# A change to a kernel

A Trainium2 kernel in Tile for eight cores. Each change is traced through the code before it is run; then its result is given, and at the end why.

## The inputs

From the reference program:

~~~python
kernel_name = 'mk_seq_postln_d1_jaxref_r4_25c299'
_drawn_inputs = setup_float32
def setup_float32(seed: int=0):
    np.random.seed(seed)
    _w = jnp.asarray
    def _L0_attn_setup():
        import jax, jax.numpy as jnp
        import numpy as np
        EPS = 1.1920929e-07
        NUM_HEADS = 16
        SOFTCAP = 50.0
        def rms_norm(x):
            return x * jax.lax.rsqrt(jnp.mean(x * x, axis=-1, keepdims=True) + EPS)
        key = jax.random.key(0)
        ks = jax.random.split(key, 5)
        B, S, D = (2, 512, 256)
        x = jax.random.normal(ks[0], (B, S, D), dtype=jnp.float32)
        w_q = jax.random.normal(ks[1], (D, D), dtype=jnp.float32) * 0.02
        w_k = jax.random.normal(ks[2], (D, D), dtype=jnp.float32) * 0.02
        w_v = jax.random.normal(ks[3], (D, D), dtype=jnp.float32) * 0.02
        w_o = jax.random.normal(ks[4], (D, D), dtype=jnp.float32) * 0.02
        return {'x': x, 'w_q': w_q, 'w_k': w_k, 'w_v': w_v, 'w_o': w_o}
    _L0_attn_in = _L0_attn_setup()
    def _L0_ffn_setup():
        import jax, jax.numpy as jnp
        import numpy as np
        EMB = 256
        FF = 4 * EMB
        def _ternary(w):
            scale = jnp.maximum(jnp.mean(jnp.abs(w)), 1e-08)
            w_t = jnp.clip(jnp.round(w / scale), -1.0, 1.0)
            return w + jax.lax.stop_gradient(w_t - w)
        key = jax.random.key(0)
        kx, k1, k2, kb1, kb2 = jax.random.split(key, 5)
        x = jax.random.normal(kx, (4, 512, EMB), dtype=jnp.float32)
        lim1 = 1.0 / np.sqrt(EMB)
        lim2 = 1.0 / np.sqrt(FF)
        W1 = jax.random.uniform(k1, (FF, EMB), jnp.float32, -lim1, lim1)
        b1 = jax.random.uniform(kb1, (FF,), jnp.float32, -lim1, lim1)
        W2 = jax.random.uniform(k2, (EMB, FF), jnp.float32, -lim2, lim2)
        b2 = jax.random.uniform(kb2, (EMB,), jnp.float32, -lim2, lim2)
        return {'x': x, 'W1': W1, 'b1': b1, 'W2': W2, 'b2': b2}
    _L0_ffn_in = _L0_ffn_setup()
    _d = {'L0_attn_x': _L0_attn_in['x'], 'L0_attn_w_q': _L0_attn_in['w_q'], 'L0_attn_w_k': _L0_attn_in['w_k'], 'L0_attn_w_v': _L0_attn_in['w_v'], 'L0_attn_w_o': _L0_attn_in['w_o'], 'L0_ffn_W1': _L0_ffn_in['W1'], 'L0_ffn_b1': _L0_ffn_in['b1'], 'L0_ffn_W2': _L0_ffn_in['W2'], 'L0_ffn_b2': _L0_ffn_in['b2']}
    _x0 = _d['L0_attn_x']
    _d['L0_attn_x'] = jax.random.normal(jax.random.fold_in(jax.random.key(0), 1), (4, 1024, 256), dtype=_x0.dtype)
    del _x0
    return _d
def setup_float32(seed=0):
    import zlib
    import numpy as np
    out = dict(_drawn_inputs(seed))
    spreads = {}
    factors = {'L0_attn_w_q': 5.643,
     'L0_attn_w_k': 5.554,
     'L0_attn_w_v': 4.208,
     'L0_attn_w_o': 4.227,
     'L0_ffn_b1': 23.418,
     'L0_ffn_b2': 64.0}
    for name, (base, spread) in spreads.items():
        noise = np.random.default_rng([zlib.crc32(name.encode()), seed]).standard_normal(out[name].shape)
        drawn = base * np.exp(spread * noise) if base else spread * noise
        out[name] = jnp.asarray(drawn.astype(out[name].dtype))
    for name, factor in factors.items():
        out[name] = (out[name] * factor).astype(out[name].dtype)
    return out
def setup_inputs():
    return {k: jnp.asarray(v).astype(jnp.bfloat16) for k, v in setup_float32(0).items()}
~~~

## The kernel

This version passes the check below. Parts that the changes do not touch are left out, as marked.

~~~python
import math
import numpy as np
import ml_dtypes
import concourse.bass as bass
import concourse.tile as tile
from concourse import mybir
from concourse.libnrt import logical_to_physical_core_id, PhysicalAddress
from concourse.replica_groups import get_dma_mask_from_physical
BF = mybir.dt.bfloat16
F32 = mybir.dt.float32
F16 = mybir.dt.float16
ALU = mybir.AluOpType
ACT = mybir.ActivationFunctionType
AX = mybir.AxisListType
S = 1024
D = 256
NQ = 512
EPS_RMS = 1.1920929e-07
EPS_LN = 1e-5
CAP = 50.0
SHIFT = 4.0
LIMIT = 0.0
FF = 1024
ORDER = (0, 1, 2, 3)
def input_shard_spec():
    return {"L0_attn_x": (("core_a", "core_b"), None, None)}
def _consts():
    p = np.arange(128)
    b16 = (p[:, None] // 16 == p[None, :] // 16) / 16.0
    sel = np.zeros((4, 128, 128))
    for j in range(4):
        for i in range(16):
            for e in range(2):
                sel[e, 32 * j + i, 32 * j + 16 * e + i] = 1
                sel[2 + e, 32 * j + 16 + i, 32 * j + 16 * e + i] = 1
    i = np.arange(32)
    seen = [np.concatenate([2 * i[None, :] + r >= (p % 64)[:, None]] + 2 * [64 + 2 * i[None, :] + r >= p[:, None]], axis=1)
            for r in range(2)]
    par = np.zeros((128, 2))
    par[:, 0] = (p // 16) % 2 == 0
    par[:, 1] = (p // 16) % 2 == 1
    b = np.concatenate([b16, *seen, sel[0], sel[1], sel[2], sel[3]], axis=1)
    hide = np.concatenate([-4.0 * (np.arange(256)[None, :] > 2 * p[:, None] + r) for r in range(2)], axis=1)
    return b.astype(ml_dtypes.bfloat16), par.astype(np.float32), hide.astype(ml_dtypes.bfloat16)
def _plan(t):
    full = []
    for c in range(t):
        for j in range(4):
            bank = []
            for i in range(4):
                e, kb = divmod(4 * c + i, 2 * t)
                bank.append((e, kb, 128 * i, 0, 128, False))
            full.append((j, bank))
    diag = []
    for j in range(4):
        bank = [(e, 2 * t, 64 * e, 64, 64, False) for e in range(2)]
        for u in range(2):
            at, q = 128 + 96 * u, 64 * u
            for e in range(2):
                bank.append((e, 2 * t + u, at, q, 32, True))
            for e in range(2):
                bank.append((e, 2 * t + u, at + 32 + 32 * e, q + 32, 32, False))
        diag.append((j, bank))
    groups = [(512, full[i:i + 2]) for i in range(0, len(full), 2)]
    return groups + [(320, diag[0:2]), (320, diag[2:4])]
def kernel(tc, ins, outs):
# ... lines 67 to 70 left out
    par_r = pid % 2
# ... lines 72 to 76 left out
    with ExitStack() as ctx, tc.manual_schedule():
        cst = ctx.enter_context(tc.sbuf_pool(name="cst", bufs=1))
        big = ctx.enter_context(tc.sbuf_pool(name="big", bufs=1))
        wk = ctx.enter_context(tc.sbuf_pool(name="wk", bufs=2))
        ident_t = cst.tile([128, 128], BF, name="ident_t")
        warm = cst.tile([128, 512], BF, name="warm")
        eps_r = cst.tile([128, 1], F32, name="eps_r")
        shift = cst.tile([128, 1], F32, name="shift")
        mhalf = cst.tile([128, 1], F32, name="mhalf")
        junk = cst.tile([128, 1], F32, name="junk")
# ... lines 87 to 91 left out
        ident = ident_t[:]
        c_b = cst.tile([128, 832], BF, name="c_b")
        c_p = cst.tile([128, 2], F32, name="c_p")
        c_h = cst.tile([128, 256], BF, name="c_h")
        b16 = c_b[:, 0:128]
        xb = big.tile([128, 8, D], BF, name="xb")
        xv = x[0].rearrange("(k p) d -> p k d", p=128)
        wq = big.tile([128, 2, D], BF, name="wq")
        wkk = big.tile([128, 2, D], BF, name="wkk")
        wv = big.tile([128, 2, D], BF, name="wv")
        wo = big.tile([128, 2, D], BF, name="wo")
        w1tn = big.tile([128, 2, 2048], BF, name="w1tn")
        w1 = w1tn[:, 0, :].rearrange("p (t d) -> p t d", t=8)
        w2 = big.tile([128, 2, FF], BF, name="w2")
        xq = big.tile([128, 4, D], BF, name="xq")
# ... lines 107 to 119 left out
        b1 = cst.tile([128, FF], BF, name="b1")
        b1c = cst.tile([8, 128], BF, name="b1c")
        b1T = cst.tile([128, 8], F32, name="b1T")
        b2 = cst.tile([128, D], BF, name="b2")
        ones_f = cst.tile([128, 128], F32, name="ones_f")
        ones_r = cst.tile([128, 256], BF, name="ones_r")
        vaug = big.tile([128, 8, 16, 32], BF, name="vaug")
        vlow = big.tile([128, 8, 16, 32], BF, name="vlow")
# ... lines 128 to 137 left out
        recv = [big.tile([128, 8, D], BF, name=f"recv{t}") for t in range(4)]
        cc = ctx.enter_context(tc.collective(
            replica_groups=[list(range(8))], shared_outs=[r[:] for r in recv], sems=4))
        xT = big.tile([128, 2, S], BF, name="xT")
        wqT = big.tile([128, 2, D], BF, name="wqT")
        wkT = big.tile([128, 2, D], BF, name="wkT")
        wvT = big.tile([128, 2, D], BF, name="wvT")
        woT = big.tile([128, 2, D], BF, name="woT")
        kT = big.tile([128, 2, S], BF, name="kT")
        qf = big.tile([128, 2, NQ], BF, name="qf")
        qx = [big.tile([128, 2, NQ], BF, name=f"qx{e}") for e in range(2)]
        kz = big.tile([128, 2, 8, 128], BF, name="kz")
        msk = cst.tile([128, 96], BF, name="msk")
        low = cst.tile([128, 96], F16, name="low")
        with tc.psum_pool(name="pro", bufs=1) as pro, tc.sbuf_pool(name="prow", bufs=3) as prow:
            def bank(dt, cols, tag="bank", bufs=6):
                return pro.tile([128, cols], dt, name=tag, tag=tag, bufs=bufs)
            def transpose_w(w, wT, tag="bank", bufs=6):
                ps = bank(BF, 1024, tag, bufs)
                for t in range(2):
                    for kt in range(2):
                        nc.tensor.transpose(ps[:, kt * 256 + t * 128: kt * 256 + t * 128 + 128],
                                            w[:, t, kt * 128:(kt + 1) * 128], ident)
                nc.vector.tensor_copy(out=wT[:], in_=ps[:, 0:512].rearrange("p (k d) -> p k d", k=2))
            def transpose_x(half):
                for kt in range(2):
                    ps = bank(BF, 1024)
                    for bk in range(4):
                        nc.tensor.transpose(ps[:, bk * 128:(bk + 1) * 128], xb[:, half * 4 + bk, kt * 128:(kt + 1) * 128], ident)
                    nc.vector.tensor_copy(out=xT[:, kt, half * 512:(half + 1) * 512], in_=ps[:, 0:512])
            wps = bank(F32, 512)
            for _ in range(5):
                nc.tensor.matmul(wps[:], warm[:, 0:128], warm[:], start=True, stop=True)
            transpose_w(wkk, wkT)
            transpose_x(0)
            xTq = xT[:].rearrange("p k (i two) -> p k i two", two=2)
            def project(u):
                kind, T, half = u["kind"], u["T"], u["half"]
                ps = u["ps"] = bank(F32, 512, u["tag"], u["bufs"])
                for kt in range(2):
                    if kind == "k":
                        nc.tensor.matmul(ps[:], wkT[:, kt, T * 128:(T + 1) * 128], xT[:, kt, half * 512:(half + 1) * 512],
                                         start=kt == 0, stop=kt == 1)
                if kind == "q":
                    for Tq in range(2):
                        for kt in range(2):
                            rhs = xTq[:, kt, half * 256:(half + 1) * 256, bass.ds(par_r, 1)].rearrange("p i o -> p (i o)")
                            nc.tensor.matmul(ps[:, 256 * Tq:256 * Tq + 256], wqT[:, kt, Tq * 128:(Tq + 1) * 128], rhs,
                                             start=kt == 0, stop=kt == 1)
                u["sq"] = prow.tile([128, 512], BF, name="sq")
                nc.scalar.activation(out=u["sq"][:], in_=ps[:], func=ACT.Square)
            def norm(u):
                kind, T, half, ps = u["kind"], u["T"], u["half"], u["ps"]
                ms = bank(F32, 512, u["tag"], u["bufs"])
                nc.tensor.matmul(ms[:], b16, u["sq"][:], start=True, stop=True)
                rs = prow.tile([128, 512], F32, name="rs")
                nc.scalar.activation(out=rs[:], in_=ms[:], func=ACT.Abs_reciprocal_sqrt, bias=eps_r[:])
                if kind == "k":
                    dst = kT[:, T, half * 512:(half + 1) * 512]
                    nc.vector.tensor_tensor(out=dst, in0=ps[:], in1=rs[:], op=ALU.mult)
                    eng = nc.vector if (T, half) == (0, 0) else nc.gpsimd
                    low = dst.rearrange("p (k c) -> p k c", c=128)[:, :, 0:64]
                    for e in range(2):
                        eng.tensor_scalar(out=kz[:, T, 4 * half:4 * half + 4, 64 * e:64 * e + 64], in0=low,
                                          scalar1=c_p[:, e:e + 1], scalar2=None, op0=ALU.mult)
                else:
                    dst = qf[:, :, half * 256:(half + 1) * 256]
                    nc.vector.tensor_tensor(out=dst, in0=ps[:].rearrange("p (t i) -> p t i", t=2),
                                            in1=rs[:].rearrange("p (t i) -> p t i", t=2), op=ALU.mult)
                    for e in range(2):
                        nc.vector.tensor_scalar(out=qx[e][:, :, half * 256:(half + 1) * 256], in0=dst,
                                                scalar1=c_p[:, e:e + 1], scalar2=None, op0=ALU.mult)
            units = [dict(kind=k, T=T, half=h, tag="bank", bufs=6)
                     for h in range(2) for k, T in (("k", 0), ("k", 1), ("q", 0))]
            units[-1].update(tag="late", bufs=2)
            project(units[0])
            project(units[1])
            transpose_w(wq, wqT)
            transpose_x(1)
            norm(units[0])
            project(units[2])
            norm(units[1])
            project(units[3])
            norm(units[2])
            project(units[4])
            nc.vector.tensor_copy(
                out=msk[:].unsqueeze(1),
                in_=c_b[:, 128:320].rearrange("p (two i) -> p two i", two=2)[:, bass.ds(par_r, 1), :])
            norm(units[3])
            project(units[5])
            norm(units[4])
            transpose_w(wv, wvT)
            norm(units[5])
        psum = ctx.enter_context(tc.psum_pool(name="ps", bufs=1, reuse_waits="tile"))
        w1T = big.tile([128, 2, FF], BF, name="w1T")
        w2T = big.tile([128, 8, D], BF, name="w2T")
        def values(kb2):
            ps = psum.tile([128, 512], F32, name="v", tag="m", bufs=2)
            for u in range(2):
                kb = kb2 * 2 + u
                for kt in range(2):
                    nc.tensor.matmul(ps[:, u * 256:(u + 1) * 256], xT[:, kt, kb * 128:(kb + 1) * 128],
                                     wvT[:, kt, :], start=kt == 0, stop=kt == 1)
            nc.vector.tensor_copy(out=vaug[:, kb2 * 2:kb2 * 2 + 2, :, 0:16],
                                  in_=ps[:].rearrange("p (u h i) -> p u h i", u=2, h=16))
            for e in range(2):
                nc.gpsimd.tensor_copy(
                    out=vlow[64 * e:64 * e + 64, 2 * kb2:2 * kb2 + 2].rearrange("p k (h e) i -> p k h e i", e=2)[:, :, :, e, :],
                    in_=vaug[0:64, 2 * kb2:2 * kb2 + 2].rearrange("p k (h e) i -> p k h e i", e=2)[:, :, :, e, :])
        def wo_weights():
            ps = psum.tile([128, 1024], BF, name="m", tag="m", bufs=2)
            for t in range(2):
                for kt in range(2):
                    nc.tensor.transpose(ps[:, kt * 256 + t * 128: kt * 256 + t * 128 + 128],
                                        wo[:, t, kt * 128:(kt + 1) * 128], ident)
            nc.tensor.transpose(ps[:, 512:520], b1c[:], ident[0:8, 0:8])
            nc.vector.tensor_copy(out=woT[:], in_=ps[:, 0:512].rearrange("p (k d) -> p k d", k=2))
            nc.vector.tensor_copy(out=b1T[:], in_=ps[:, 512:520])
        def ternary(w, tn, nm):
            flat = w.rearrange("p a b -> p (a b)")
            sums = cst.tile([128, 4], F32, name=f"sum{nm}")
            tot = cst.tile([128, 1], F32, name=f"tot{nm}")
            thr = cst.tile([128, 3], F32, name=f"thr{nm}")
            def absolute(pc):
                nc.vector.tensor_reduce(out=sums[:, pc:pc + 1], in_=flat[:, pc * 512:(pc + 1) * 512], axis=AX.X, op=ALU.add,
                                        apply_absolute_value=True)
            def total():
                nc.vector.tensor_reduce(out=tot[:], in_=sums[:], axis=AX.X, op=ALU.add)
            def threshold():
                pt = psum.tile([128, 512], F32, name="m", tag="m", bufs=2)
                nc.tensor.matmul(pt[:, 0:1], ones_f[:], tot[:], start=True, stop=True)
                nc.vector.tensor_scalar(out=thr[:, 0:1], in0=pt[:, 0:1], scalar1=1.0 / (FF * D), scalar2=1e-8, op0=ALU.mult, op1=ALU.max)
                nc.vector.tensor_scalar(out=thr[:, 1:2], in0=thr[:, 0:1], scalar1=0.5, scalar2=None, op0=ALU.mult)
                nc.vector.tensor_scalar(out=thr[:, 2:3], in0=thr[:, 0:1], scalar1=-0.5, scalar2=None, op0=ALU.mult)
            def cut(pc):
                sl = slice(pc * 512, (pc + 1) * 512)
                neg = wk.tile([128, 512], BF, name="neg")
                nc.vector.tensor_scalar(out=neg[:], in0=flat[:, sl], scalar1=thr[:, 2:3], scalar2=None, op0=ALU.is_lt)
                nc.vector.scalar_tensor_tensor(out=tn[:, sl], in0=flat[:, sl], scalar=thr[:, 1:2], in1=neg[:],
                                               op0=ALU.is_gt, op1=ALU.subtract)
            return absolute, total, threshold, cut
        def w1_transpose(t1, kt):
            t1v = t1.rearrange("p (t d) -> p t d", t=8)
            ps = psum.tile([128, 1024], BF, name="m", tag="m", bufs=2)
            for ft in range(8):
                nc.tensor.transpose(ps[:, ft * 128:(ft + 1) * 128], t1v[:, ft, kt * 128:(kt + 1) * 128], ident)
            nc.vector.tensor_copy(out=w1T[:, kt, :], in_=ps[:])
        def w2_transpose(t2, f4):
            t2v = t2.rearrange("p (t f) -> p t f", t=2)
            ps = psum.tile([128, 1024], BF, name="m", tag="m", bufs=2)
            for u in range(4):
                for ot in range(2):
                    nc.tensor.transpose(ps[:, u * 256 + ot * 128:u * 256 + ot * 128 + 128],
                                        t2v[:, ot, (f4 * 4 + u) * 128:(f4 * 4 + u + 1) * 128], ident)
            nc.vector.tensor_copy(out=w2T[:, f4 * 4:(f4 + 1) * 4, :], in_=ps[:].rearrange("p (u d) -> p u d", u=4))
# ... lines 293 to 295 left out
        def make_tile(t):
# ... lines 297 to 303 left out
            c.yT = [big.tile([128, 2, 128], BF, name=f"yT{t}{T}") for T in range(2)]
            c.zT = wk.tile([128, 2, 128], BF, name="zT", bufs=4)
            c.h = wk.tile([128, 8, 128], F32, name="h", bufs=3) if t != ORDER[-1] else None
            c.hT = wk.tile([128, 8, 128], BF, name="hT", bufs=4)
# ... lines 308 to 312 left out
        def scores(g):
            sc = g.sc = psum.tile([128, 2, 512], F32, name="sc", tag="sc", bufs=2)
            for i in range(len(g.banks[0][1])):
                for b, (j, bank) in enumerate(g.banks):
                    e, kb, col, q0, w, shared = bank[i]
                    q0 += 128 * g.c.t
                    if shared and e:
                        continue
                    keys = kz[32 * j:32 * j + 32, g.T, kb, :] if shared else kT[32 * j:32 * j + 32, g.T, kb * 128:(kb + 1) * 128]
                    rhs = qf if shared else qx[e]
                    nc.tensor.matmul(sc[:, b, col:col + w], keys, rhs[32 * j:32 * j + 32, g.T, q0:q0 + w], start=True, stop=True)
        def tanh(g, st):
            if st.th is None:
                st.th = wk.tile([128, 3072], F16, name="th", bufs=3)
            n = g.cols * len(g.banks)
            g.at = st.size
            st.size += n
            nc.scalar.activation(out=st.th[:, g.at:g.at + n].rearrange("p (b w) -> p b w", w=g.cols),
                                 in_=g.sc[:, 0:len(g.banks), 0:g.cols], func=ACT.Tanh, scale=1.0 / (4.0 * CAP))
            if st is steps[-1]:
                v = st.th[:, g.at:g.at + n].rearrange("p (b w) -> p b w", w=g.cols)
                v = v[:, :, 128:320].rearrange("p b (u w) -> p b u w", u=2)
                nc.vector.tensor_tensor(out=v, in0=v, op=ALU.add,
                                        in1=low[:].unsqueeze(1).unsqueeze(1).to_broadcast([128, len(g.banks), 2, 96]))
        def exps(st):
            st.pt = wk.tile([128, 3072], BF, name="pt", bufs=3)
            nc.scalar.activation(out=st.pt[:, 0:st.size], in_=st.th[:, 0:st.size], func=ACT.Exp, scale=CAP, bias=shift[:])
            for g in st.groups:
                g.p = st.pt[:, g.at:g.at + g.cols * len(g.banks)].rearrange("p (b w) -> p b w", w=g.cols)
                if g.cols == 320 and st is not steps[-1]:
                    v = g.p[:, :, 128:320].rearrange("p b (u w) -> p b u w", u=2)
                    nc.vector.tensor_tensor(out=v, in0=v, op=ALU.mult,
                                            in1=msk[:].unsqueeze(1).unsqueeze(1).to_broadcast([128, len(g.banks), 2, 96]))
        def pairs(groups):
            out = []
            for g in groups:
                if out and len(out[-1]) == 1 and out[-1][0].T == g.T and out[-1][0].c is g.c and out[-1][0].cols == g.cols \
                        and not {j for j, _ in out[-1][0].banks} & {j for j, _ in g.banks}:
                    out[-1].append(g)
                else:
                    out.append([g])
            return out
        def pv(groups):
            for pair in pairs(groups):
                c, T = pair[0].c, pair[0].T
                if c.acc[T] is None:
                    c.acc[T] = psum.tile([128, 2, 256], F32, name="acc", tag="acc", bufs=2)
                acc = c.acc[T]
                for i in range(len(pair[0].banks[0][1])):
                    for g, b, j, bank in [(g, b, j, bank) for g in pair for b, (j, bank) in enumerate(g.banks)]:
                        e, kb, col, q0, w, shared = bank[i]
                        h = 8 * T + 2 * j + e
                        c.left[T] -= 1
                        first = (T, j) not in c.seen
                        c.seen.add((T, j))
                        val = vlow if shared else vaug
                        nc.tensor.matmul(acc[32 * j:32 * j + 32, e, q0:q0 + w], val[:, kb, h, :],
                                         g.p[:, b, col:col + w], start=first, stop=c.left[T] < 4,
                                         skip_group_check=True)
                if c.left[T] == 0:
                    ev = c.evs[T] = wk.tile([128, 2, 128], BF, name="ev", bufs=3)
                    nc.vector.tensor_copy(out=ev[:], in_=acc[:, :, 0:128])
                    if c.t != ORDER[-1] or T == 0:
                        push(on_pe, 2, normalize, c, T)
        def normalize(c, T):
            ev = c.evs[T]
            yl = psum.tile([128, 2, 128], F32, name="m", tag="m", bufs=2)
            for k in (1, 0):
                for e in range(2):
                    nc.tensor.matmul(yl[:, k, :], selv[:, 2 * k + e, :], ev[:, e, :], start=e == 0, stop=e == 1)
            rl = wk.tile([128, 128], F32, name="rl")
            nc.vector.reciprocal(out=rl[:], in_=yl[:, 1, :])
            nc.vector.tensor_tensor(out=c.yT[T][:, 0, :], in0=yl[:, 0, :], in1=rl[:], op=ALU.mult)
            if T == 1:
                push(on_pe, 2, attn_out, c)
        unsafe = []
        drm = ctx.enter_context(tc.tile_pool(name="drm", bufs=1, space=bass.MemoryType.DRAM))
        flag = cst.tile([1, 1], mybir.dt.int32, name="flag")
        DECIDERS = [mybir.EngineType.PE, mybir.EngineType.Pool]
        def check():
            sq = big.tile([128, 2, S], mybir.dt.int16, name="sq")
            for i, src in enumerate((kT[:, 0, :], kT[:, 1, :], qf[:].rearrange("p a b -> p (a b)"))):
                nc.gpsimd.tensor_tensor(out=sq[:, min(i, 1), :].bitcast(BF), in0=src, in1=src, op=ALU.mult)
                if i:
                    nc.gpsimd.tensor_tensor(out=sq[:, 0, :], in0=sq[:, 0, :], in1=sq[:, 1, :], op=ALU.max)
            n = S // 2
            while n:
                nc.gpsimd.tensor_tensor(out=sq[:, 0, 0:n], in0=sq[:, 0, 0:n], in1=sq[:, 0, n:2 * n], op=ALU.max)
                n //= 2
            most = cst.tile([1, 1], F32, name="most")
            nc.gpsimd.tensor_reduce(out=most[:], in_=sq[:, 0, 0:1].bitcast(BF), axis=AX.C, op=ALU.max)
            nc.gpsimd.tensor_scalar(out=flag[:], in0=most[:], scalar1=LIMIT, scalar2=None, op0=ALU.is_gt)
            push(on_pe, 14, decide)
        def decide():
            unsafe.append(nc.values_load(flag[0:1, 0:1], engines=DECIDERS, min_val=0, max_val=1))
            for arm in tc.Switch({mybir.EngineType.Pool: unsafe[0]}, 2):
                if arm:
                    exact()
        def exact():
            pool = nc.gpsimd
            qd = drm.tile([D, NQ], BF, name="qd")
            kd = drm.tile([D, S], BF, name="kd")
            vd = drm.tile([16, S, 16], BF, name="vd")
            yd = drm.tile([128, D], BF, name="yd")
            num = big.tile([128, 2], F32, name="num")
            kv = xb[:].rearrange("p a b -> p (a b)")
            prod = w1tn[:].rearrange("p a b -> p (a b)").bitcast(F32)
            qb = big.tile([128, 16], BF, name="qb")
            u = big.tile([128, S], F32, name="ue")
            w = big.tile([128, 256], F32, name="we")
            y = big.tile([128, 16], F32, name="y16")
            ye = big.tile([128, D], BF, name="ye")
            yt = big.tile([128, 128], BF, name="yt")
            pool.memset(num[:, 0:1], math.e)
            pool.memset(num[:, 1:2], -1.0)
            pool.dma_start(out=qd[:].rearrange("(T p) i -> p T i", p=128), in_=qf[:])
            pool.dma_start(out=kd[:].rearrange("(T p) i -> p T i", p=128), in_=kT[:])
            for kb in range(8):
                pool.dma_start(out=vd[:, kb * 128:(kb + 1) * 128, :].rearrange("h p d -> p h d"), in_=vaug[:, kb, :, 0:16])
            def fold(buf, n, op):
                while n > 1:
                    n //= 2
                    op(buf[:, 0:n], buf[:, n:2 * n])
            def add(a, b):
                pool.tensor_tensor(out=a, in0=a, in1=b, op=ALU.add)
            def larger(a, b):
                pool.tensor_tensor(out=a, in0=a, in1=b, op=ALU.subtract)
                pool.tensor_scalar(out=a, in0=a, scalar1=0.0, scalar2=None, op0=ALU.max)
                add(a, b)
            def power(buf):
                pool.tensor_tensor(out=buf, in0=num[:, 0:1].to_broadcast([128, 128]), in1=buf, op=ALU.pow)
            for c in tiles:
                for h in range(16):
                    pool.dma_start(out=qb[:], in_=qd[16 * h:16 * h + 16, 128 * c.t:128 * c.t + 128].rearrange("d i -> i d"))
                    blocks = [u[:, 128 * b:128 * b + 128] for b in range(2 * c.t + 2)]
                    for b, ub in enumerate(blocks):
                        kb = kv.rearrange("p (d k) -> p d k", d=16)
                        pd = prod.rearrange("p (d k) -> p d k", d=16)
                        pool.dma_start(out=kb, in_=kd[16 * h:16 * h + 16, 128 * b:128 * b + 128].unsqueeze(0).to_broadcast([128, 16, 128]))
                        pool.tensor_tensor(out=pd, in0=kb, in1=qb[:].unsqueeze(2).to_broadcast([128, 16, 128]), op=ALU.mult)
                        fold(pd, 16, add)
                        pool.tensor_scalar(out=ub, in0=pd[:, 0], scalar1=2.0 / (4.0 * CAP), scalar2=None, op0=ALU.mult)
                        power(ub)
                        pool.tensor_scalar(out=ub, in0=ub, scalar1=1.0, scalar2=None, op0=ALU.add)
                        pool.tensor_tensor(out=ub, in0=ub, in1=num[:, 1:2].to_broadcast([128, 128]), op=ALU.pow)
                        pool.tensor_scalar(out=ub, in0=ub, scalar1=-2.0, scalar2=1.0, op0=ALU.mult, op1=ALU.add)
                    pool.tensor_tensor(out=u[:, 256 * c.t:256 * c.t + 256], in0=u[:, 256 * c.t:256 * c.t + 256], in1=c_h[:], op=ALU.add)
                    top, den = w[:, 0:128], w[:, 128:256]
                    pool.tensor_copy(out=top, in_=blocks[0])
# ... lines 462 to 488 left out
        def moments(src):
            st = wk.tile([128, 6], F32, name="st", bufs=4)
            nc.vector.bn_stats(out=st[:], in_=src)
            return st
        def spread(st):
            mv = wk.tile([128, 2], F32, name="mv", bufs=4)
            ve = wk.tile([128, 1], F32, name="ve", bufs=4)
            rstd = wk.tile([128, 1], F32, name="rstd", bufs=4)
            nc.vector.bn_aggr(out=mv[:], in_=st[:])
            nc.vector.tensor_scalar(out=ve[:], in0=mv[:, 1:2], scalar1=EPS_LN, scalar2=None, op0=ALU.add)
            nc.gpsimd.tensor_tensor(out=rstd[:], in0=ve[:], in1=mhalf[:], op=ALU.pow)
            return mv, rstd
        def project_out(c, halves):
            if 0 in halves:
                c.wops = psum.tile([128, 512], F32, name="m", tag="m", bufs=2)
            for J in halves:
                nc.tensor.matmul(c.wops[:, 0:256], c.yT[J][:, bass.ds(unsafe[0], 1), :].rearrange("p o q -> p (o q)"), woT[:, J, :],
                                 start=J == 0, stop=J == 1)
        def attn_out(c):
            project_out(c, (0, 1) if c is not cz else (1,))
            wops = c.wops
            c.r = wk.tile([128, 256], F32, name="r", bufs=3)
            nc.vector.tensor_tensor(out=c.r[:], in0=wops[:, 0:256], in1=xq[:, c.t, :], op=ALU.add)
            c.st = moments(c.r[:])
            if c is not cz:
                c.st = spread(c.st)
                push(on_dve, 1, normed_rows, c)
        def normed_rows(c):
            mv, rstd = c.st
            c.zb = wk.tile([128, 256], BF, name="zb", bufs=3)
            nc.vector.tensor_scalar(out=c.zb[:], in0=c.r[:], scalar1=mv[:, 0:1], scalar2=rstd[:], op0=ALU.subtract, op1=ALU.mult)
            c.z = wk.tile([128, 256], F32, name="z", bufs=4)
            if c is not cz:
                nc.gpsimd.tensor_scalar(out=c.z[:], in0=c.r[:], scalar1=mv[:, 0:1], scalar2=rstd[:], op0=ALU.subtract, op1=ALU.mult)
            push(on_pe, 1, turned_rows, c)
        def turned_rows(c):
            tp = psum.tile([128, 1024], BF, name="m", tag="m", bufs=2)
            for kt in range(2):
                nc.tensor.transpose(tp[:, kt * 128:(kt + 1) * 128], c.zb[:, kt * 128:(kt + 1) * 128], ident)
            nc.vector.tensor_copy(out=c.zT[:], in_=tp[:, 0:256].rearrange("p (k q) -> p k q", k=2))
            if c is not cz:
                nc.gpsimd.tensor_tensor(out=c.z[:], in0=c.z[:], in1=b2[:], op=ALU.add)
                push(on_pe, 1, hidden, c, 0)
                push(on_pe, 2, hidden, c, 4)
        def bias(hp, f):
            for u in range(2):
                nc.tensor.matmul(hp[:, u, :], b1[:, (f + u) * 128:(f + u + 1) * 128], ones_r[:, 0:128], start=u == 0, stop=False,
                                 skip_group_check=True)
        def up(hp, c, f, biased=False):
            for u in range(2 if biased else 4):
                for kt in range(2):
                    nc.tensor.matmul(hp[:, u, :], w1T[:, kt, (f + u) * 128:(f + u + 1) * 128], c.zT[:, kt, :],
                                     start=kt == 0 and not biased, stop=kt == 1, skip_group_check=biased)
        def hidden(c, f):
            hp = psum.tile([128, 4, 128], F32, name="m", tag="m", bufs=2)
            up(hp, c, f)
            nc.vector.tensor_tensor(out=c.h[:, f:f + 4, :], in0=hp[:], in1=b1T[:, f:f + 4].unsqueeze(2).to_broadcast([128, 4, 128]),
                                    op=ALU.add)
        def down(fp, c, f, biased=False):
            for ft in range(f, f + 4):
                nc.tensor.matmul(fp, c.hT[:, ft, :], w2T[:, ft, :], start=ft == 0 and not biased, stop=ft == 7)
        def residual(fp, c):
            c.r2 = wk.tile([128, 256], F32, name="r2", bufs=4)
            nc.vector.tensor_tensor(out=c.r2[:], in0=fp, in1=c.z[:], op=ALU.add)
        def result(c):
            mv, rstd = c.scale
            c.ob = big.tile([128, D], BF, name=f"ob{c.t}")
            nc.vector.tensor_scalar(out=c.ob[:], in0=c.r2[:], scalar1=mv[:, 0:1], scalar2=rstd[:], op0=ALU.subtract, op1=ALU.mult)
        def ship(cs):
            for arm in tc.SwitchCoreId([mybir.EngineType.Pool, mybir.EngineType.SP], n=256):
                rank = arm.logical % 8
                root = logical_to_physical_core_id(arm.logical - rank, arm.node_id_4, trn_type="TRN2")
                pa = PhysicalAddress.from_phys(root, node_id=arm.node_id_4)
                mask = get_dma_mask_from_physical(int(arm) % 128, root)
                use = [e for e in range(16) if mask >> e & 1][:8]
                for c in cs if rank else ():
                    cc.remote_dma(recv[c.t][:, rank, :], c.ob[:], remote_sem=cc.sems[c.t], pid=pa.pnc,
                                  routing_id=pa.rid, dma_engine_mask=sum(1 << e for e in use))
                if rank == 0:
                    if ca in cs:
                        cc.wait_entry_barrier(synchronizes=[r[:] for r in recv])
                    for c in cs:
                        nc.gpsimd.tensor_copy(out=recv[c.t][:, 0, :], in_=c.ob[:])
                        cc.wait_inc(cc.sems[c.t], 56, acquire=[recv[c.t][:]])
                        ov = out[:, 256 * c.t:256 * (c.t + 1), :].rearrange("b (p two) d -> p b (two d)", two=2)
                        rv = recv[c.t][:].rearrange("p (b two) d -> p b (two d)", two=2)
                        nc.sync.dma_start(out=ov, in_=rv)
        slots = [0]
        on_pe, on_dve = [], []
        def push(queue, delay, f, *a):
            queue.append((slots[0] + delay, f, a))
        def slot():
            slots[0] += 1
            for queue in (on_dve, on_pe):
                for i, (ready, f, a) in enumerate(queue):
                    if ready <= slots[0] and (f is not hidden or weights_done) and (f is not attn_out or unsafe) \
                            and (f is not decide or weights_done):
                        del queue[i]
                        f(*a)
                        break
        weights_done = []
        def weight_chain(w, tn, nm, transposes, then):
            absolute, total, threshold, cut = ternary(w, tn, nm)
            def sums(pc):
                absolute(pc)
                if pc < 3:
                    push(on_dve, 1, sums, pc + 1)
                else:
                    total()
                    push(on_pe, 1, limit)
            def limit():
                threshold()
                push(on_dve, 1, cuts, 0)
            def cuts(pc):
                cut(pc)
                if pc < 3:
                    push(on_dve, 1, cuts, pc + 1)
                else:
                    push(on_pe, 1, turn, 0)
            def turn(k):
                transposes(tn, k)
                if k == 0:
                    push(on_pe, 1, turn, 1)
                else:
                    then()
            push(on_dve, 1, sums, 0)
        for kb2 in range(1, 4):
            push(on_pe, 4 * kb2 - 3, values, kb2)
        push(on_pe, 2, check)
        push(on_pe, 2, wo_weights)
        tn2 = big.tile([128, 2048], BF, name="tn2")
        weight_chain(w1, w1tn[:, 1, :], "1", w1_transpose, lambda: (
            weights_done.append(1), weight_chain(w2[:], tn2[:], "2", w2_transpose, lambda: None)))
        tiles = [make_tile(t) for t in ORDER]
        groups = []
        for c in tiles:
            for T in range(2):
                for cols, banks in c.plan:
                    g = Group()
                    g.c, g.T, g.cols, g.banks = c, T, cols, banks
                    groups.append(g)
        steps = []
        for i, g in enumerate(groups):
            n = g.cols * len(g.banks)
            if i in (0, 2, len(groups) - 2) or steps[-1].cols + n > 3072:
                st = Step()
                st.groups, st.cols, st.size, st.th = [], 0, 0, None
                steps.append(st)
            steps[-1].groups.append(g)
            steps[-1].cols += n
        nc.gpsimd.tensor_scalar(out=low[:], in0=msk[:], scalar1=4.0, scalar2=-4.0, op0=ALU.mult, op1=ALU.add)
        todo = list(groups[2:])
        def advance(st, before):
            n = len(st.groups)
            before = pairs(before)
            for i, g in enumerate(st.groups):
                tanh(g, st)
                if todo:
                    scores(todo.pop(0))
                for pair in before[i * len(before) // n:(i + 1) * len(before) // n]:
                    pv(pair)
                slot()
        scores(groups[0])
        scores(groups[1])
        values(0)
        for g in steps[0].groups:
            tanh(g, steps[0])
            scores(todo.pop(0))
        ca, cb, cd, cz = tiles
        for k, st in enumerate(steps):
            before = steps[k - 1].groups if k else []
            if k + 1 < len(steps):
                advance(steps[k + 1], before)
            else:
                while on_pe or on_dve:
                    slot()
                hp = [psum.tile([128, 2, 128], F32, name=f"hp{f}", tag=tag, bufs=2) for f, tag in ((0, "sc"), (1, "acc"))]
                fpa = psum.tile([128, 256], F32, name="fpa", tag="sc", bufs=2)
                for f in range(2):
                    bias(hp[f][:], 2 * f)
                wps = psum.tile([128, 512], F32, name="wps", tag="m", bufs=2)
                for _ in range(4):
                    nc.tensor.matmul(wps[:], warm[:, 0:128], warm[:], start=True, stop=True)
                pv(before)
            exps(st)
# ... lines 674 to 678 left out
        hp.append(psum.tile([128, 4, 128], F32, name="hp2", tag="acc", bufs=2))
        for _ in range(2):
            nc.tensor.matmul(hp[2][:].rearrange("p a b -> p (a b)"), warm[:, 0:128], warm[:], start=True, stop=True)
        bias(hp[2][:], 4)
        down(fpa[:], ca, 0)
# ... lines 684 to 688 left out
        fpb = psum.tile([128, 256], F32, name="fpb", tag="m", bufs=2)
        down(fpb[:], cb, 0)
        down(fpb[:], cb, 4)
        fpd = psum.tile([128, 256], F32, name="fpd", tag="sc", bufs=2)
# ... lines 693 to 695 left out
        off = wk.tile([128, 1], F32, name="off")
# ... lines 697 to 711 left out
        fpz = psum.tile([128, 256], F32, name="fpz", tag="m", bufs=2)
        nc.tensor.matmul(fpz[:], ident, b2[:], start=True, stop=False)
        hp.append(psum.tile([128, 2, 128], F32, name="hp3", tag="m", bufs=2))
# ... lines 715 to 726 left out
~~~

## The check

Each version is built for the chip and then run in the instruction-level simulator with its race detector on. The run must end, and the outputs must be finite and agree with the reference within bounds. A version can fail by a data race, a semaphore race, a deadlock, NaN or inf, wrong values, a read of memory that it has not written, or a refusal by the build. The simulator fills memory that was never written with NaN and refuses most reads of bytes that still belong to an earlier tile. Tile gives a tile its slot at its first write; tiles of one tag take their slots in the order in which the code first writes them, while other ready work may be reordered; a deadlock over slots is found when the kernel is built. The race detector takes semaphore waits and drains, with what follows from them, as order. Queue order serves between TensorE's matmuls and transposes, except in the row-tile case below; on another engine it does not order a compute instruction's write after an earlier compute instruction's read, whatever the distance. It also counts as data races, when nothing orders them, two engines on one PSUM bank and 32-partition quadrant, reads included; two matmuls from different row tiles of one tiling mode into one bank and quadrant; and two Pool instructions in which different Q7 cores both read or both write the same 16 partitions, the cores being counted from each operand's start partition. A wait on an engine's compute instruction covers its earlier compute instructions. Most reads of SBUF or PSUM bytes last written under another tensor's name are refused, padding included.

## Change 1, to the kernel above

~~~diff
--- before.py
+++ after.py
@@ -19,7 +19,7 @@
 EPS_LN = 1e-5
 CAP = 50.0
 SHIFT = 4.0
-LIMIT = 0.0
+LIMIT = 18.0
 FF = 1024
 ORDER = (0, 1, 2, 3)
 def input_shard_spec():
@@ -195,10 +195,9 @@
                 if kind == "k":
                     dst = kT[:, T, half * 512:(half + 1) * 512]
                     nc.vector.tensor_tensor(out=dst, in0=ps[:], in1=rs[:], op=ALU.mult)
-                    eng = nc.vector if (T, half) == (0, 0) else nc.gpsimd
                     low = dst.rearrange("p (k c) -> p k c", c=128)[:, :, 0:64]
                     for e in range(2):
-                        eng.tensor_scalar(out=kz[:, T, 4 * half:4 * half + 4, 64 * e:64 * e + 64], in0=low,
+                        nc.vector.tensor_scalar(out=kz[:, T, 4 * half:4 * half + 4, 64 * e:64 * e + 64], in0=low,
                                           scalar1=c_p[:, e:e + 1], scalar2=None, op0=ALU.mult)
                 else:
                     dst = qf[:, :, half * 256:(half + 1) * 256]
@@ -207,28 +206,74 @@
                     for e in range(2):
                         nc.vector.tensor_scalar(out=qx[e][:, :, half * 256:(half + 1) * 256], in0=dst,
                                                 scalar1=c_p[:, e:e + 1], scalar2=None, op0=ALU.mult)
-            units = [dict(kind=k, T=T, half=h, tag="bank", bufs=6)
-                     for h in range(2) for k, T in (("k", 0), ("k", 1), ("q", 0))]
-            units[-1].update(tag="late", bufs=2)
+            units = [dict(kind=k, T=T, half=0, tag="bank", bufs=6) for k, T in (("k", 0), ("k", 1), ("q", 0))]
             project(units[0])
             project(units[1])
             transpose_w(wq, wqT)
-            transpose_x(1)
             norm(units[0])
             project(units[2])
             norm(units[1])
-            project(units[3])
             norm(units[2])
-            project(units[4])
             nc.vector.tensor_copy(
                 out=msk[:].unsqueeze(1),
                 in_=c_b[:, 128:320].rearrange("p (two i) -> p two i", two=2)[:, bass.ds(par_r, 1), :])
-            norm(units[3])
-            project(units[5])
-            norm(units[4])
-            transpose_w(wv, wvT)
-            norm(units[5])
         psum = ctx.enter_context(tc.psum_pool(name="ps", bufs=1, reuse_waits="tile"))
+        def turn_wv():
+            ps = psum.tile([128, 1024], BF, name="m", tag="m", bufs=2)
+            for t in range(2):
+                for kt in range(2):
+                    nc.tensor.transpose(ps[:, kt * 256 + t * 128: kt * 256 + t * 128 + 128],
+                                        wv[:, t, kt * 128:(kt + 1) * 128], ident)
+            nc.vector.tensor_copy(out=wvT[:], in_=ps[:, 0:512].rearrange("p (k d) -> p k d", k=2))
+        def turn_x():
+            ps = psum.tile([128, 1024], BF, name="m", tag="m", bufs=2)
+            for kt in range(2):
+                for bk in range(4):
+                    nc.tensor.transpose(ps[:, kt * 512 + bk * 128:kt * 512 + bk * 128 + 128],
+                                        xb[:, 4 + bk, kt * 128:(kt + 1) * 128], ident)
+            nc.vector.tensor_copy(out=xT[:, :, 512:1024], in_=ps[:].rearrange("p (k c) -> p k c", k=2))
+        def late_project(u):
+            ps = psum.tile([128, 512], F32, name="m", tag="m", bufs=2)
+            if u["kind"] == "k":
+                for kt in range(2):
+                    nc.tensor.matmul(ps[:], wkT[:, kt, u["T"] * 128:u["T"] * 128 + 128], xT[:, kt, 512:1024],
+                                     start=kt == 0, stop=kt == 1)
+            else:
+                for T in range(2):
+                    for kt in range(2):
+                        rhs = xTq[:, kt, 256:512, bass.ds(par_r, 1)].rearrange("p i o -> p (i o)")
+                        nc.tensor.matmul(ps[:, 256 * T:256 * T + 256], wqT[:, kt, T * 128:T * 128 + 128], rhs,
+                                         start=kt == 0, stop=kt == 1)
+            raw = u["raw"] = wk.tile([128, 512], F32, name="raw", bufs=2)
+            nc.vector.tensor_copy(out=raw[:], in_=ps[:])
+            sq = u["sq"] = wk.tile([128, 512], BF, name="neg")
+            nc.gpsimd.tensor_tensor(out=sq[:], in0=raw[:], in1=raw[:], op=ALU.mult)
+            push(on_pe, 2, late_square, u)
+        def late_square(u):
+            ms = psum.tile([128, 512], F32, name="m", tag="m", bufs=2)
+            nc.tensor.matmul(ms[:], b16, u["sq"][:], start=True, stop=True)
+            rs = u["rs"] = wk.tile([128, 512], F32, name="lrs", bufs=1)
+            nc.vector.tensor_scalar(out=rs[:], in0=ms[:], scalar1=EPS_RMS, scalar2=None, op0=ALU.add)
+            nc.gpsimd.tensor_tensor(out=rs[:], in0=rs[:], in1=mhalf[:].to_broadcast([128, 512]), op=ALU.pow)
+            push(on_dve, 2, late_norm, u)
+        def late_norm(u):
+            T, raw, rs = u["T"], u["raw"], u["rs"]
+            if u["kind"] == "k":
+                dst = kT[:, T, 512:1024]
+                nc.vector.tensor_tensor(out=dst, in0=raw[:], in1=rs[:], op=ALU.mult)
+                low = dst.rearrange("p (k c) -> p k c", c=128)[:, :, 0:64]
+                for e in range(2):
+                    nc.vector.tensor_scalar(out=kz[:, T, 4:8, 64 * e:64 * e + 64], in0=low,
+                                            scalar1=c_p[:, e:e + 1], scalar2=None, op0=ALU.mult)
+                if T == 1:
+                    push(on_pe, 1, check)
+            else:
+                dst = qf[:, :, 256:512]
+                nc.vector.tensor_tensor(out=dst, in0=raw[:].rearrange("p (t i) -> p t i", t=2),
+                                        in1=rs[:].rearrange("p (t i) -> p t i", t=2), op=ALU.mult)
+                for e in range(2):
+                    nc.vector.tensor_scalar(out=qx[e][:, :, 256:512], in0=dst,
+                                            scalar1=c_p[:, e:e + 1], scalar2=None, op0=ALU.mult)
         w1T = big.tile([128, 2, FF], BF, name="w1T")
         w2T = big.tile([128, 8, D], BF, name="w2T")
         def values(kb2):
@@ -614,8 +659,9 @@
             push(on_dve, 1, sums, 0)
         for kb2 in range(1, 4):
             push(on_pe, 4 * kb2 - 3, values, kb2)
-        push(on_pe, 2, check)
-        push(on_pe, 2, wo_weights)
+        for i, (kind, T) in enumerate((("q", 0), ("k", 0), ("k", 1))):
+            push(on_pe, 2 + i, late_project, dict(kind=kind, T=T))
+        push(on_pe, 5, wo_weights)
         tn2 = big.tile([128, 2048], BF, name="tn2")
         weight_chain(w1, w1tn[:, 1, :], "1", w1_transpose, lambda: (
             weights_done.append(1), weight_chain(w2[:], tn2[:], "2", w2_transpose, lambda: None)))
@@ -650,6 +696,8 @@
                 slot()
         scores(groups[0])
         scores(groups[1])
+        turn_wv()
+        turn_x()
         values(0)
         for g in steps[0].groups:
             tanh(g, steps[0])
~~~

### Trace

1. The diff, hunk by hunk.
 - `LIMIT = 18.0`: the threshold compared with `most` in `check`, hence the value of `flag` and `unsafe[0]`.
 - `norm`: the `kz` writes all move to VectorE (half 0 only now).
 - `units`: half 0 only. Removed from the prologue: `transpose_x(1)`, three half-1 units, `transpose_w(wv, wvT)` and the tag "late".
 - New `turn_wv`, `turn_x`: PSUM tag "m" (bufs 2), writing `wvT` and `xT[:, :, 512:1024]`.
 - New `late_project`, `late_square`, `late_norm`: tag "m", and `wk` tags "raw" (bufs 2), "neg" (bufs 2, shared with `cut`), "lrs" (bufs 1). They write `kT`, `kz`, `qf`, `qx` half 1.
 - Pushes: `late_project` for q, k0, k1 with delays 2, 3, 4; `wo_weights` delay 5; `check` now pushed from `late_norm` of k1.
 - `turn_wv()` and `turn_x()` before `values(0)`.

2. `LIMIT`. Does 18 change the path? Keys and queries are RMS-normalised over 16 values, so a square is at most about 16, and bf16 rounding stays below 18. `flag` becomes 0, `unsafe[0]` is 0, and `project_out` reads `c.yT[J][:, 0, :]`, which `normalize` writes. `exact` is partly left out, but its arm is not taken. This closes.

3. Engines of the new operands. GpSimd squares `raw` (SBUF) into `sq` (SBUF); its pow reads `rs` and `mhalf`, SBUF too. VectorE evacuates PSUM. The Trainium skill's PSUM page bars GpSimd from PSUM; no new Pool operand lies there. `raw` [128, 512] F32 has the `ps` shape, and the 2-byte `ps[:, 0:512]` reads match the old `transpose_w`. `turn_x` fills 1024 bf16 columns, 2 KiB, one bank. All legal.

4. `turn_wv` and `turn_x` come before `values(0)`, so `wvT` is written before its first reader, and `xT` half 1 before `late_project` and `values(2)`. Closed by the two inserted calls.

5. When does each late piece run? `slot()` adds one, then runs the first ready entry of `on_dve` and of `on_pe`. The first step holds groups 0 and 1 and calls no slot. From group 2 on, group i ends with slot i-1, so slot 1 belongs to group 2.
 Starting `on_pe`, with ready values: values1:1, values2:5, values3:9, q:2, k0:3, k1:4, wo:5. By slot:
 - 1: values(1).
 - 2: `late_project` q; pushes its `late_square` ready 4.
 - 3: `late_project` k0; its square ready 5. `normalize` of tile 0, T 0 was pushed just before, ready 4.
 - 4: `late_project` k1; its square ready 6.
 - 5: values(2), first in the list.
 - 6: `wo_weights`, ahead of q's square in the list.
 - 7: `late_square` q; pushes `late_norm` q on `on_dve`, ready 9.
 - 8: `normalize`.
 - 9: `late_norm` q on `on_dve`; values(3) on `on_pe`.

6. Tag "raw". `raw = u["raw"] = wk.tile([128, 512], F32, name="raw", bufs=2)` is first written by `nc.vector.tensor_copy(out=raw[:], in_=ps[:])`. The writes are q at slot 2 (buffer 0), k0 at slot 3 (buffer 1) and k1 at slot 4, which needs a third place. When is a place released? A `raw` has two readers: the GpSimd square and the multiply by `rs` in `late_norm`. The last reader of q's `raw` is `nc.vector.tensor_tensor(out=dst, in0=raw[:]...` at slot 9. The one for k0 is later still.

7. Can k1's copy get its place? It must wait for `late_norm` q. Both are VectorE instructions, and the copy is written five slots earlier under `tc.manual_schedule()`. VectorE's queue is strict FIFO by the Trainium skill's PSUM and TensorE pages, so nothing behind the copy starts. Behind it on VectorE are the `vaug` copy of values(2), the `woT` and `b1T` copies, `rs = ms + EPS_RMS` of `late_square` q, and then `late_norm` q itself. The copy waits for an instruction behind it in its own queue. That is a cycle.

8. Could reordering open it? Suppose other ready VectorE work may pass the copy. Then `late_norm` q still needs `ms`, an "m" tile first written after those of k1, values(2) and `wo_weights`. k1's `ps` holds one of the two "m" places until the stuck copy reads it. If the two places are given in turn, k0 has the first and k1 the second, values(2) takes the first, and `wo_weights` waits for k1's: a second cycle. If any free place serves, the remaining one could carry values(2), `wo_weights` and `ms` in succession and this second cycle would open. To open the whole loop, VectorE would have to leave the written order, and so would GpSimd, where the pow for q stands behind k1's square, which reads k1's `raw`; both go against the manual schedule.

9. The neighbouring tags. "neg": k1's `sq` is a third tile of two, but q's `sq` is released by the TensorE matmul at slot 7, and its writer is on GpSimd. TensorE does not wait for k1's `sq` before that, so this tag alone has no cycle. "lrs" has one buffer: q's is released at slot 9 and k0's is written at slot 10, after it. Only "raw" closes a loop on one engine.

10. Is `qx` half 1 written before its readers? `_plan` gives two groups per T for tile 0, four for tile 1 and six for tile 2, so tile 2 starts at group 4 + 8 = 12 (the call of `_plan` inside `make_tile` is left out). `scores(todo.pop(0))` in the iteration of group i issues group i+2, so group 12 is issued with i = 10, before slot 9. Its first bank is unshared with `q0 = 256`, so it reads `qx[0][0:32, 0, 256:384]`. `late_norm` q writes those columns in slot 9, later in program order. No printed line writes them earlier, since the prologue now covers half 0 only. This read meets unwritten bytes if the program gets that far.

11. The late keys, for completeness. Square k0 runs at slot 10 and its norm at 12; group 16, the first diagonal of tile 2, is issued before slot 13. Square k1 runs at slot 12 and its norm at 14; group 22 comes before slot 19. Keys are in time, k0 by one slot.

12. Ranking. Two faults stand. The "raw" cycle follows from VectorE's order as written, and a deadlock over slots is found while building, before any instruction executes. The early `qx` read would show only in the simulator, as NaN or an unwritten read, if the cycle were opened by reordering. The forecast is a deadlock over the two "raw" places, with the unwritten read as second candidate.

Verdict before the run: it deadlocks (chance of passing: 3 in 100).

### Result

The version deadlocked.

~~~text
concourse.bass_interp.DeadlockException: Deadlock detected!
Tile raw_481 (needed by I-482, InstTensorCopy from kernel.py::248) is waiting for a slot of tag 'raw' (without tag= or offset=, a tile's tag is its name) of pool 'wk' (bufs=2); all of that tag's slots are held by raw_423, raw_449.
Tile m_556 (needed by I-557, InstMatmult from kernel.py::296) is waiting for a slot of tag 'm' (without tag= or offset=, a tile's tag is its name) of pool 'ps' (bufs=2); all of that tag's slots are held by m_478, v_495.
If the tiles on a line above must be live at the same time, raise bufs= for their tag or give some of them another tag.
Core 0, ins I-484, InstTensorTensor from kernel.py::250 deadlocked waiting for instruction I-482, InstTensorCopy from kernel.py::248 to complete in instruction I-484
Core 0, ins I-500, InstTensorCopy from kernel.py::286 deadlocked waiting for instruction I-482, InstTensorCopy from kernel.py::248 to start in instruction I-500
Core 0, ins I-501, InstTensorCopy from kernel.py::289 deadlocked waiting for instruction I-500, InstTensorCopy from kernel.py::286 to complete in instruction I-501
Core 0, ins I-501, InstTensorCopy from kernel.py::289 deadlocked waiting for instruction I-484, InstTensorTensor from kernel.py::250 to start in instruction I-501
Core 0, ins I-502, InstTensorCopy from kernel.py::289 deadlocked waiting for instruction I-500, InstTensorCopy from kernel.py::286 to complete in instruction I-502
Core 0, ins I-502, InstTensorCopy from kernel.py::289 deadlocked waiting for instruction I-501, InstTensorCopy from kernel.py::289 to start in instruction I-502
Core 0, ins I-555, InstTensorCopy from kernel.py::419 deadlocked waiting for instruction I-500, InstTensorCopy from kernel.py::286 to start in instruction I-555
Core 0, ins I-558, InstMatmult from kernel.py::296 deadlocked waiting for instruction I-557, InstMatmult from kernel.py::296 to start in instruction I-558
[cut]
~~~

## Trying a fix

Steps 6, 7 and 10 found both faults. `raw_481`, k1's copy I-482, waits on `raw_423` and `raw_449`; `m_556` waits behind `m_478` and `v_495`. The message is cut. A repair can put `late_norm` q ahead of k1's projection and ahead of group 12, which spacing the pushes does without another buffer.

~~~diff
--- before.py
+++ after.py
@@ -660,5 +660,5 @@
         for kb2 in range(1, 4):
             push(on_pe, 4 * kb2 - 3, values, kb2)
-        for i, (kind, T) in enumerate((("q", 0), ("k", 0), ("k", 1))):
+        for i, (kind, T) in ((0, ("q", 0)), (1, ("k", 0)), (5, ("k", 1))):
             push(on_pe, 2 + i, late_project, dict(kind=kind, T=T))
         push(on_pe, 5, wo_weights)
~~~

With k1 ready at 7, `late_square` q runs at slot 4 and `late_norm` q at 6, before k1's third `raw` at 7 and before group 12. The square of k0 follows at 8 and its norm at 10, before group 16; k1's norm at 14 precedes group 22. One `lrs` suffices. `check` moves to about slot 15 and `decide` to 29, still before the final drain. Left-out lines and SBUF space remain the risk. Chance of passing: 77 in 100.

The patched version was refused by the build.

~~~text
(TensorTensor: I-915)Source Kernel "test_kernel:timed_kernel"File "kernel.py",line 442 [ERROR] [NCC_EBIR039] Integer operation max with dtype int16 not supported on Pool engine - This operation/dtype combination is not supported on Pool engine. Bitwise ops (and, or, xor, not) are only supported on DVE for 32-bit integers. abs_value_int is a unary op and not valid for TensorTensor.
~~~

### A second try, on top of the first

The run shows the first fault gone: no deadlock is reported, and a refusal by the build, which the deadlock had hidden, now shows. I-915 at line 442 is, counted from line 419 of the first message, `nc.gpsimd.tensor_tensor(out=sq[:, 0, :]` with `op=ALU.max`. `sq` is declared int16, so this is an integer max on Pool, which the message refuses. The halving loop repeats the same operation with `sq[:, 0, 0:n]`. Neither line was touched by change 1 or the first patch, so what exposed them is not visible in print. A repair has to supply the maximum in a legal form. Squares are bf16 values, so VectorE can take their maximum in that dtype exactly; both places move there, and `sq` becomes bf16, which drops the bitcasts. GpSimd keeps the squares and the reduction across partitions.

~~~diff
--- before.py
+++ after.py
@@ -436,15 +436,15 @@
         DECIDERS = [mybir.EngineType.PE, mybir.EngineType.Pool]
         def check():
-            sq = big.tile([128, 2, S], mybir.dt.int16, name="sq")
+            sq = big.tile([128, 2, S], BF, name="sq")
             for i, src in enumerate((kT[:, 0, :], kT[:, 1, :], qf[:].rearrange("p a b -> p (a b)"))):
-                nc.gpsimd.tensor_tensor(out=sq[:, min(i, 1), :].bitcast(BF), in0=src, in1=src, op=ALU.mult)
+                nc.gpsimd.tensor_tensor(out=sq[:, min(i, 1), :], in0=src, in1=src, op=ALU.mult)
                 if i:
-                    nc.gpsimd.tensor_tensor(out=sq[:, 0, :], in0=sq[:, 0, :], in1=sq[:, 1, :], op=ALU.max)
+                    nc.vector.tensor_tensor(out=sq[:, 0, :], in0=sq[:, 0, :], in1=sq[:, 1, :], op=ALU.max)
             n = S // 2
             while n:
-                nc.gpsimd.tensor_tensor(out=sq[:, 0, 0:n], in0=sq[:, 0, 0:n], in1=sq[:, 0, n:2 * n], op=ALU.max)
+                nc.vector.tensor_tensor(out=sq[:, 0, 0:n], in0=sq[:, 0, 0:n], in1=sq[:, 0, n:2 * n], op=ALU.max)
                 n //= 2
             most = cst.tile([1, 1], F32, name="most")
-            nc.gpsimd.tensor_reduce(out=most[:], in_=sq[:, 0, 0:1].bitcast(BF), axis=AX.C, op=ALU.max)
+            nc.gpsimd.tensor_reduce(out=most[:], in_=sq[:, 0, 0:1], axis=AX.C, op=ALU.max)
             nc.gpsimd.tensor_scalar(out=flag[:], in0=most[:], scalar1=LIMIT, scalar2=None, op0=ALU.is_gt)
             push(on_pe, 14, decide)
~~~

No integer maximum is left on Pool in the printed lines, and the bf16 maximum picks one of its inputs, so `most` keeps its value. VectorE now waits for GpSimd squares inside `check`, but those depend only on earlier VectorE work, so no cycle forms. The tile keeps its size. A further refusal in another instruction, or a fault of the run itself, could still have been hidden and is the main risk. Chance of passing: 76 in 100.

The patched version passed the check.

The run confirms the whole patched version, though not on a chip. It cures the deadlock and the refused maximum, and the pass shows that step 10's early `qx` read is gone too. The first try says that the trace found both faults, but by recount the unpatched order held one more: a wait over the single "lrs" place, told below, which the spacing also removes. Projection k1 moves from slot 4 to 7, q's square from 7 to 4, its norm from 9 to 6, and k1's square from 11 to 12; `values(3)` stays at slot 9. The maxima leave GpSimd for VectorE, which gives up that split of work. By recount nothing waits in a loop. No other printed place needs mending.

## Why change 1 failed

The order deadlocks because `tc.manual_schedule()` holds VectorE to the written order, and the place was to be freed by an instruction behind the one waiting for it. Before the change the prologue kept each product in a PSUM tile, of tag "bank" with six places or, for the last unit, "late" with two, and ran each `norm` about one projection behind.

The rule behind the refused maximum comes from the build's own message: an int16 `max` is not supported on the Pool engine, while a bf16 `max` on VectorE was accepted. The lines in `check` were the same in the kernel that passed, so nothing printed shows what had protected them. That an engine change alone, or a dtype change alone, would have served is untested.

On a chip. The build stops while the instructions are being ordered, so no program exists and nothing reaches a chip.

The trace in hindsight. The forecast was right, and by the real cause; steps 6 and 7 decided it. The message settles step 8's doubt: VectorE keeps the written order.

Step 5 has a slip that misleads later steps. "`normalize` of tile 0, T 0 was pushed just before, ready 4" comes too early: `before` is empty in the first `advance`, so `pv` of groups 0 and 1 runs with group 7 and pushes it before slot 6, ready 7. Slot 8 therefore runs k0's square, not `normalize`. The list also leaves out `limit`, which `sums` pushes in slot 4.

This makes step 9 false. k0's `rs` is first written at slot 8, while q's `rs` holds the one "lrs" place until `late_norm` q at slot 9. Both are VectorE instructions, so "lrs" closes a loop as well, and a third "raw" buffer alone would not have removed the deadlock. Step 12's count of two faults misses it. In step 11 k0's square runs at slot 8 and its norm at 10, and k1's at 11 and 13, so k0's keys are in time by more than one slot.

Step 10's second fault was never seen by itself. By recount `scores` of group 12 comes before slot 9, whose `late_norm` first writes those `qx` columns; this rests on left-out lines not filling `qx`. In the patched version that norm runs at slot 6. The trace did not foresee the refusal of the integer maximum, and the unchanged lines gave it no cause to look there.

To carry over. When a change queues several producers before their consumers, count the live tiles of each tag against its `bufs`, and see whether the instruction that frees a place stands behind the waiting one on the same in-order engine, or depends on work that does.
